# A change to a kernel

A Trainium2 kernel in raw Bass. Each change is traced through the code before it is run; then its result is given, and at the end why.

## The inputs

From the reference program:

~~~python
kernel_name = 'mk_decoder_preln_d1_seqx_r8_a13c59'
~~~

The reference program's inputs, by name, type and shape:

~~~text
x: float32 [4, 256, 256]
itok_BxS_13_99985: int32 [4, 256]
ctx_2048: float32 [4, 256, 256]
L0_attn_wq_codes: float32 [256, 2048]
L0_attn_wq_scales: float32 [8, 2048]
L0_attn_bq: float32 [2048]
L0_attn_wk_codes: float32 [256, 2048]
L0_attn_wk_scales: float32 [8, 2048]
L0_attn_bk: float32 [2048]
L0_attn_wv_codes: float32 [256, 2048]
L0_attn_wv_scales: float32 [8, 2048]
L0_attn_bv: float32 [2048]
L0_attn_wo_codes: float32 [2048, 256]
L0_attn_wo_scales: float32 [64, 256]
L0_attn_bo: float32 [256]
L0_ffn_router_w: float32 [32, 256]
L0_ffn_bias: float32 [32]
L0_ffn_w_gate: float32 [32, 256, 128]
L0_ffn_w_up: float32 [32, 256, 128]
L0_ffn_w_down: float32 [32, 128, 256]
L0_ffn_sw_gate: float32 [256, 128]
L0_ffn_sw_up: float32 [256, 128]
L0_ffn_sw_down: float32 [128, 256]
~~~

## The kernel

This version passes the check below. Parts that the changes do not touch are left out, as marked.

~~~python
from contextlib import ExitStack
import concourse.bass as bass
from concourse import mybir
F32 = mybir.dt.float32
F32R = mybir.dt.float32r
F16 = mybir.dt.float16
BF16 = mybir.dt.bfloat16
U32 = mybir.dt.uint32
I32 = mybir.dt.int32
ALU = mybir.AluOpType
ACT = mybir.ActivationFunctionType
AX = mybir.AxisListType
P = 128
T = 1024
D = 256
NT = T // P
KT = D // P
B, S = 4, 256
H, HD = 16, 128
FEAT = H * HD
QB = 32
G = H // 2
PAIRS = 2 * B
SCALE = float(HD) ** -0.5
EPS = 1e-5
NROUTE = 4
VOCAB = 12500
HALF = 512
NH = T // HALF
NE, TOPK, FI = 32, 4, 128
SLOTS = 128
# ... lines 32 to 39 stand in the diff
H0, VC, H1, WC = 0, 1, 2, 3
def wait(eng, sem, value):
    if isinstance(value, int) and value <= 0:
        return
    eng.wait_ge(sem, value)
def apart(eng):
    eng.nop(nofuse=True)
# ... lines 47 to 59 left out
PREP_SLOTS = {1: H0, 5: VC, 6: H1, 7: WC}
# ... lines 61 to 63 left out
class Plan:
    def __init__(self, g):
        self.g = g
        self.first = isinstance(g, int) and g == 0
        self.last = isinstance(g, int) and g == G - 1
        self.slots = slot_tiles(self.first, self.last)
        n = 0
        self.tiles = []
# ... lines 72 to 88 left out
        kind, m, hp, half = t
        at = {(Q, 0): 0, (K, 0): 1, (Q, 1): 2, (K, 1): 3}[(m, half)] + 1
# ... lines 91 to 113 left out
    def w_tile_number(self, b):
        for s, t, number, pos, place in self.tiles:
            if t[0] == "w" and t[3] == b and s < PAIRS:
# ... lines 117 to 123 stand in the diff
    body(Plan(0))
    with eng.Fori(1, G - 1) as g:
        body(Plan(g))
    body(Plan(G - 1))
def decoder_layer(nc, a, out):
    ctx = ExitStack()
    with ctx:
        def sb(name, shape, dt=F32):
            return ctx.enter_context(nc.sbuf_tensor(name, shape, dt))
        def sem(name):
            return ctx.enter_context(nc.semaphore(name))
        bank = [ctx.enter_context(nc.psum_tensor(f"bank{n}", [P, HALF], F32)) for n in range(8)]
        bS, bP, bO, bJ = bank[0:2], bank[2:4], bank[4:6], bank[6:8]
# ... lines 137 to 142 stand in the diff
        bo_b = sb("bo_b", [P, D])
        b_rows = sb("b_rows", [3 * H, HD])
        b_col = sb("b_col", [P, 3 * H])
        rw_rows = sb("rw_rows", [NE, D])
        rwT = sb("rwT", [P, KT, NE])
        rb = sb("rb", [P, NE])
        sgu = sb("sgu", [P, KT, 2, FI])
        sdn = sb("sdn", [P, D])
        iota_t = sb("iota_t", [P, TILES], F16)
        powers = sb("powers", [1, TILES // PACK, PACK])
        iota_f = sb("iota_f", [NE, NT])
        before = sb("before", [P, P], BF16)
        upto = sb("upto", [NE, NE], BF16)
        ones = sb("ones", [P, P], BF16)
# ... lines 157 to 165 left out
        oT_hi = sb("oT_hi", [P, 2, T], F32R)
# ... lines 167 to 175 stand in the diff
        rinv = sb("rinv", [P, 2, 2])
# ... lines 177 to 179 left out
        sd = sb("sd", [P, NT])
# ... lines 181 to 187 stand in the diff
        hidT = sb("hidT", [P, 2, SLOTS])
# ... lines 189 to 193 left out
        mask = sb("mask", [P, NROUTE, T])
        arena_end = nc.sbuf_base
        cursor = [arena_at]
        def later(name, shape, dt=F32):
            n = {F32: 4, I32: 4, U32: 4, F16: 2, BF16: 2}[dt]
            for m in shape[1:]:
                n *= m
            t = nc.alloc_sbuf_tensor_at(name, shape, dt, offset=cursor[0])
            cursor[0] += -(-n // 32) * 32
            assert cursor[0] <= arena_end
            return t
# ... lines 205 to 221 left out
        tiles_b = later("tiles_b", [NE, P], BF16)
        end_e = later("end_e", [NE, 1])
# ... lines 224 to 229 stand in the diff
        slot_i = later("slot_i", [P, TOPK, NT], I32)
# ... lines 231 to 237 stand in the diff
        source = later("source", [P, TILES], I32)
        src = later("src", [P, STEPS], I32)
        cursor[0] = many_at
# ... lines 241 to 248 stand in the diff
        gu_lo = pT_lo[:, :, :, :].rearrange("p a q k -> p a (q k)")
        zeros = sb("zeros", [1, P], BF16)
        d_x = [sem(f"d_x{half}") for half in range(2)]
        d_b, d_bo, d_ids, d_cw = sem("d_b"), sem("d_bo"), sem("d_ids"), sem("d_cw")
        d_w = [sem(f"d_w{c}") for c in range(4)]
        d_out = sem("d_out")
        p_const = sem("p_const")
        p_mask = sem("p_mask")
# ... lines 257 to 269 left out
        t_o, a_o, v_o = sem("t_o"), sem("a_o"), sem("v_o")
# ... lines 271 to 273 left out
        v_w = sem("v_w")
# ... lines 275 to 279 left out
        d_r, d_sw, d_h = sem("d_r"), sem("d_sw"), sem("d_h")
        d_m = sem("d_m")
        t_rw, v_rw = sem("t_rw"), sem("v_rw")
        a_hf, v_hf = sem("a_hf"), sem("v_hf")
        t_r, a_r, v_r = sem("t_r"), sem("a_r"), sem("v_r")
        t_gu, a_s, v_h = sem("t_gu"), sem("a_s"), sem("v_h")
        t_hT, a_hT, t_dn = sem("t_hT"), sem("a_hT"), sem("t_dn")
        v_sh, a_y = sem("v_sh"), sem("a_y")
# ... lines 288 to 293 stand in the diff
        bX, bG, bH, bY = bank[0:2], bank[2:4], bank[4:6], bank[6:8]
        SH = NT
        h_dram = nc.dram_tensor("h_dram", (T, D), F32, kind="Internal").ap()
        y_dram = nc.dram_tensor("y_dram", (TILES * SLOTS, D), F32, kind="Internal").ap()
        x_rows = a["x"].rearrange("b s d -> (b s) d").rearrange("(t p) d -> p t d", p=P)
        out_rows = out.rearrange("b s d -> (b s) d").rearrange("(t p) d -> p t d", p=P)
# ... lines 300 to 311 stand in the diff
                                      spread(scales[m][kt * 4:kt * 4 + 4, bass.ds(col, HD)])).then_inc(d_w[c], 16)
            elif c == VC:
                col = g * (2 * HD)
                dst_c = st_c[c][:, :, :].rearrange("p (t n) e -> p t (n e)", t=KT)
                dst_s = st_s[c][:, :, :].rearrange("p (t n) e -> p t (n e)", t=KT)
                eng.dma_start(dst_c, codes[V][:, :, bass.ds(col, 2 * HD)]).then_inc(d_w[c], 16)
                for kt in range(KT):
                    eng.dma_start(dst_s[:, kt, :],
                                  spread(scales[V][kt * 4:kt * 4 + 4, bass.ds(col, 2 * HD)])).then_inc(d_w[c], 16)
            else:
                dst_c = st_c[c][:, :, :].rearrange("p (h n) e -> p h (n e)", h=2)
                dst_s = st_s[c][:, :, :].rearrange("p (h n) e -> p h (n e)", h=2)
                eng.dma_start(dst_c, wo_codes[:, bass.ds(g * 2, 2), :]).then_inc(d_w[c], 16)
                for hp in range(2):
                    eng.dma_start(dst_s[:, hp, :],
                                  spread(a["wo_scales"][bass.ds(g * 8 + hp * 4, 4), :])).then_inc(d_w[c], 16)
        DMAS = {H0: 6, VC: 3, H1: 6, WC: 3}
        HT = NT // 2
# ... lines 330 to 333 left out
        def routed(n):
            return n // (NROUTE * KT), n // KT % NROUTE, n % KT
# ... lines 336 to 348 stand in the diff
                for c in chunks:
                    sp.wait_ge(p_wl, g * 4 + 3 + {H0: 1, VC: 2, H1: 3, WC: 4}[c])
                    load_chunk(sp, c, g + (1 if c == WC else 2))
            reload(0, (H0, VC, H1, WC))
# ... lines 353 to 358 stand in the diff
                es = slice(q * EB, (q + 1) * EB)
                gate = a["w_gate"][es, :, :].rearrange("e (t p) i -> p e t i", p=P)
                up = a["w_up"][es, :, :].rearrange("e (t p) i -> p e t i", p=P)
                down = a["w_down"][es, :, :].rearrange("e p d -> p e d")
                gu = moe_w[:, es, 0:2 * D].rearrange("p e (t m) -> p e t m", t=KT)
                for t in range(KT):
                    sp.dma_start(gu[:, :, t, 0:FI], gate[:, :, t, :]).then_inc(d_m, 16)
                    sp.dma_start(gu[:, :, t, FI:2 * FI], up[:, :, t, :]).then_inc(d_m, 16)
                sp.dma_start(moe_w[:, es, 2 * D:EW], down).then_inc(d_m, 16)
            for half in range(2):
# ... lines 369 to 374 stand in the diff
                for u in range(STEPS):
                    sp.wait_ge(a_y, it * STEPS + u + 1)
                    sp.dma_start(y_dram[bass.ds((it * STEPS + u) * SLOTS, SLOTS), :], ysb[:, u, :]).then_inc(d_y[u], 16)
# ... lines 378 to 384 stand in the diff
        def _(pool):
            def prep(c, wm, load_count, free=None):
                wait(pool, d_w[c], load_count)
                pool.tensor_tensor(st_c[c][:, :, :], st_c[c][:, :, :], st_s[c][:, :, :], ALU.mult).then_inc(p_wm, 1)
                wait(pool, p_wm, wm)
                wait(pool, a_wh, wm)
                pool.tensor_tensor(w_lo[c][:, :, :], st_c[c][:, :, :], w_hi[c][:, :, :], ALU.subtract).then_inc(p_wl, 1)
            pool.memset(ident[:, :], 0.0).then_inc(p_const, 1)
            pool.memset(zeros[:, :], 0.0).then_inc(p_const, 1)
# ... lines 394 to 431 stand in the diff
                half, e, ft = routed(n)
                pool.wait_ge(a_z, n + 1)
                pool.tensor_tensor(gact[:, n % 4, :], gact[:, n % 4, :], mask[:, e, half * HALF:(half + 1) * HALF],
                                   ALU.mult).then_inc(p_gm, 1)
# ... lines 436 to 446 left out
            def gathers(it, first):
                for u in range(STEPS):
                    index = source[:, u:u + 1]
                    if not first:
                        wait(pool, t_x, (it - 1) * STEPS + (u + PACK if u % PACK == 0 else u + 1))
                        if u % PACK == 0:
                            pool.tensor_copy(src[:, u:u + PACK], source[:, bass.ds(it * STEPS + u, PACK)]).then_inc(p_src, 1)
                            wait(pool, p_src, (it - 1) * (STEPS // PACK) + u // PACK + 1)
                        apart(pool)
                        index = src[:, u:u + 1]
# ... lines 457 to 470 stand in the diff
            tiles = range(half * HT, (half + 1) * HT)
            hs = slice(half * HT, (half + 1) * HT)
            def statistics():
                for t in tiles:
                    dve.bn_stats(bn[:, t, :], src[:, t, :]).then_inc(v_ln, 1)
            def variances():
                for i, t in enumerate(tiles):
                    dve.wait_ge(v_ln, base + i + 1)
                    dve.bn_aggr(mv[:, t, :], bn[:, t, :]).then_inc(v_ln, 1)
                dve.wait_ge(v_ln, base + 2 * HT)
                dve.tensor_scalar(var[:, hs], mv[:, hs, 1], EPS, None, ALU.add).then_inc(v_ln, 1)
            def reciprocals():
                dve.wait_ge(a_sd, 2 * n + half + 1)
                k = base + 2 * HT + 1
                dve.reciprocal(rstd[:, hs], sd[:, hs]).then_inc(v_ln, 1)
                dve.wait_ge(v_ln, k + 1)
                dve.tensor_tensor(nt1[:, hs], rstd[:, hs], rstd[:, hs], ALU.mult).then_inc(v_ln, 1)
                dve.wait_ge(v_ln, k + 2)
                dve.tensor_tensor(nt1[:, hs], nt1[:, hs], var[:, hs], ALU.mult).then_inc(v_ln, 1)
                dve.wait_ge(v_ln, k + 3)
                dve.tensor_scalar(nt1[:, hs], nt1[:, hs], -0.5, 1.5, ALU.mult, ALU.add).then_inc(v_ln, 1)
                dve.wait_ge(v_ln, k + 4)
                dve.tensor_tensor(rstd[:, hs], rstd[:, hs], nt1[:, hs], ALU.mult).then_inc(v_ln, 1)
                dve.wait_ge(v_ln, k + 5)
            def rows():
                for t in tiles:
                    dve.tensor_scalar(h_row[:, t, :], src[:, t, :], mv[:, t, 0:1], rstd[:, t:t + 1],
                                      ALU.subtract, ALU.mult).then_inc(v_ln, 1)
            return statistics, variances, reciprocals, rows
        def ln_scalar(act, n, half):
            act.wait_ge(v_ln, (2 * n + half) * LN_STEPS + 2 * HT + 1)
            hs = slice(half * HT, (half + 1) * HT)
            act.activation(sd[:, hs], var[:, hs], ACT.Sqrt).then_inc(a_sd, 1)
        def ln_tensor(pe, n, half, banks):
            for kt in range(KT):
                for i in range(HT):
                    t = half * HT + i
                    pe.wait_ge(v_ln, (2 * n + half + 1) * LN_STEPS - HT + i + 1)
                    mm = pe.transpose(banks[kt][:, i * P:i * P + P], h_row[:, t, kt * P:kt * P + P], ident[:, :])
                mm.then_inc(t_ln, 1)
        def ln_high(act, n, half, banks):
            for kt in range(KT):
                act.wait_ge(t_ln, 4 * n + 2 * half + kt + 1)
                act.copy(hT_hi[:, kt, half * HALF:(half + 1) * HALF], banks[kt][:, :]).then_inc(a_ln, 1)
        def ln_low(dve, n, half, banks):
            sl = slice(half * HALF, (half + 1) * HALF)
            for kt in range(KT):
                dve.wait_ge(a_ln, 4 * n + 2 * half + kt + 1)
                dve.tensor_tensor(hT_lo[:, kt, sl], banks[kt][:, :], hT_hi[:, kt, sl], ALU.subtract).then_inc(v_lnlo, 1)
        FIRST = [bank[2:4], bank[4:6]]
        @block.tensor
        def _(pe):
# ... lines 523 to 525 left out
                return pe.matmul(o, l_hi, r_hi, start=False, stop=stop, skip_group_check=share)
# ... lines 527 to 540 stand in the diff
                if pl is not None:
                    which, value = pl.freed(pos)
                    wait(pe, {"qk": v_qk, "v": v_v, "w": v_w, "ctx": v_c}[which], value)
                elif pos >= 2:
                    wait(pe, v_qk, pos - 1)
# ... lines 546 to 602 left out
            def attend(pl, i):
# ... lines 604 to 609 left out
                for kt in range(2):
                    mm = mm3(bO[i % 2][:, 0:S], v_hi[:, 2 * b + kt, hp, :], v_lo[:, 2 * b + kt, hp, :],
# ... lines 612 to 617 stand in the diff
                for i in range(PAIRS + (DRAIN + 1 if pl.last else 0)):
# ... lines 619 to 640 left out
            def post(n):
                half, e, ft = routed(n)
                pe.wait_ge(v_g, n + 1)
                for j in range(4):
                    yb = ENDS[half][j // 2][:, (j % 2) * D:(j % 2) * D + D]
# ... lines 646 to 656 stand in the diff
                    zero(0 if n == 1 else 1)
# ... lines 658 to 660 left out
                    post(n - BEHIND)
# ... lines 662 to 674 stand in the diff
                gate_up(n, None, lambda kt: hT_f[:, kt, n * P:(n + 1) * P])
# ... lines 676 to 720 left out
            for t in range(NT):
                mm = pe.matmul(bank[1][0:NE, 0:1], member[:, t, :], ones[:, 0:1], start=t == 0, stop=t == NT - 1)
            mm.then_inc(t_r, 1)
# ... lines 724 to 726 left out
            pe.matmul(bank[2][0:NE, 0:1], upto[:, :], tiles_b[:, 0:1], start=True, stop=True)
# ... lines 728 to 755 stand in the diff
                        row_turn(j + 1, 0, it + 1)
# ... lines 757 to 763 stand in the diff
                        hidden_turn(u - 1 + STEPS)
# ... lines 765 to 800 stand in the diff
                src = bJ[pos % 2]
# ... lines 802 to 815 left out
                apart(act)
# ... lines 817 to 823 stand in the diff
                        p = pl.pair(i)
                        wait(act, v_max, p + 1)
                        wait(act, t_pT, p - 3 if not (pl.first and i < 4) else 0)
                        for qt in range(2):
                            ex = act.activation(prob[:, i % 4, qt, :], bS[i % 2][:, qt * S:(qt + 1) * S], ACT.Exp,
                                                bias=nmax[:, i % 2, qt:qt + 1], scale=SCALE,
# ... lines 830 to 838 left out
                    if not (pl.first and i < ATTEND) and i < PAIRS + ATTEND:
# ... lines 840 to 846 left out
                        act.activation(oT_hi[:, hp, b * S:(b + 1) * S], bO[j % 2][:, 0:S], ACT.Identity,
# ... lines 848 to 855 stand in the diff
                            kind = {VC: "v", H1: "qk", WC: "w"}[c]
                            wait(act, t_j, [tile[2] for tile in pl.tiles if tile[1][0] == kind and tile[0] < PAIRS][-1] + 1)
# ... lines 858 to 903 left out
            def trip(it, first, last):
                for u in range(STEPS + (2 if last else 0)):
                    j = it * STEPS + u
                    if u < STEPS:
                        silu(u, j + SH)
                    if not (first and u < 1) and u < STEPS + 1:
                        hidden_copy(u - 1 + STEPS, j - 1 + SH)
                    if not (first and u < 2):
                        wait(act, t_dn, j - 1 + SH)
                        s = (u - 2) % STEPS
                        if not first:
                            wait(act, d_y[s], (it + 1 if u >= 2 else it) * 16)
                        act.copy(ysb[:, s, :], bY[u % 2][:, 0:D]).then_inc(a_y, 1)
            trip(0, True, False)
            with act.Fori(1, TRIPS - 1) as it:
                trip(it, False, False)
# ... lines 920 to 935 stand in the diff
                src = bJ[pos % 2]
# ... lines 937 to 951 left out
                else:
                    wait(dve, a_qk, pos + 1 if pl is None else pl.qk_count(t))
                    g_h = 0 if pl is None else (pl.g + (1 if kind == "next" else 0)) * 2 + hp
                    dve.scalar_tensor_tensor(out=qk_lo[:, hp, m, n * HALF:(n + 1) * HALF], in0=src[:, :],
                                             scalar=b_col[:, bass.ds(g_h + m * H, 1)],
# ... lines 957 to 962 stand in the diff
                    if i < PAIRS:
# ... lines 964 to 988 left out
                    if not (pl.first and i < ATTEND) and i < PAIRS + ATTEND:
# ... lines 990 to 993 left out
                        dve.scalar_tensor_tensor(out=oT_lo[:, hp, b * S:(b + 1) * S], in0=bO[j % 2][:, 0:S],
                                                 scalar=b_col[:, bass.ds(head, 1)], in1=oT_hi[:, hp, b * S:(b + 1) * S],
                                                 op0=ALU.add, op1=ALU.subtract).then_inc(v_o, 1)
                    if pl.last and i == PAIRS + 2:
                        dve.wait_ge(v_w, 4 * G - 1)
                        for part in ln_vector(dve, 1, 0, x_acc):
                            part()
# ... lines 1001 to 1011 stand in the diff
            def add_routed(half):
# ... lines 1013 to 1038 left out
            def add_shared(t):
                dve.wait_ge(t_dn, t + 1)
                dve.tensor_tensor(x_acc[:, t, :], bY[t % 2][:, 0:D], x_acc[:, t, :], ALU.add).then_inc(v_sh, 1)
# ... lines 1042 to 1071 left out
            dve.tensor_tensor(member[:, :, :].rearrange("p t e -> p e t"), two[:, :, 0, :], two[:, :, 1, :],
                              ALU.add).then_inc(v_r, 1)
# ... lines 1074 to 1096 stand in the diff
            with nc.allow_low_precision(reason="integers under 2 ** 20"):
                dve.tensor_reduce(packed[:, :], expert[:, :].rearrange("p (w i) -> p w i", i=PACK), AX.X, ALU.add).then_inc(v_r, 1)
# ... lines 1099 to 1109 left out
            own(dve.tensor_tensor(in_tile[:, :, :], iota_tc[:, :, :], part_h[:, 0, :].unsqueeze(1).to_broadcast([P, TILES, CH]),
                                  ALU.is_equal))
# ... lines 1112 to 1117 stand in the diff
            own(dve.tensor_reduce(gain[:, :, :], work[:, :, :, :].rearrange("p e k t -> p k t e"), AX.X, ALU.add))
            own(dve.tensor_reduce(gsum[:, :], gain[:, :, :].rearrange("p k t -> p t k"), AX.X, ALU.add))
# ... lines 1120 to 1126 left out
            def trip(it, last):
                for u in range(STEPS):
                    j = it * STEPS + u
                    if u < STEPS - 1 or not last:
                        row_copy(j + 1, u + 1)
                    product(u, j + SH)
            row_copy(0, 0)
# ... lines 1134 to 1148 stand in the diff
        **{n: f"L0_ffn_{n}" for n in ("router_w", "bias", "w_gate", "w_up", "w_down",
                                      "sw_gate", "sw_up", "sw_down")}}
# ... lines 1151 to 1165 left out
~~~

## The check

Each version is built for the chip and then run in the instruction-level simulator with its race detector on. The run must end, and the outputs must be finite and agree with the reference within bounds. A version can fail by a data race, a semaphore race, a deadlock, NaN or inf, wrong values, a read of memory that it has not written, or a refusal by the build. The simulator fills memory that was never written with NaN and refuses most reads of bytes that still belong to an earlier tile.

## Change 1, to the kernel above

~~~diff
--- before.py
+++ after.py
@@ -32,8 +32,9 @@
 TILES = (T * TOPK + NE * (SLOTS - 1)) // SLOTS + 1
 STEPS = 8
 TRIPS = TILES // STEPS
+LAST = 1
 PACK = 4
-assert TRIPS * STEPS == TILES == 64
+assert TRIPS * STEPS == TILES == 64 and STEPS == 2 * PACK
 CH = TOPK * NT
 EW = 3 * D
 Q, K, V, W = 0, 1, 2, 3
@@ -117,7 +118,7 @@
                 return number
     def weights(self, chunk, ahead):
         if ahead == 0 and self.first and chunk != WC:
-            return {H0: 1, VC: 2, H1: 3}[chunk]
+            return {H0: 1, H1: 2, VC: 3}[chunk]
         base = self.g * 4 + 3 if (ahead or chunk == WC) else (self.g - 1) * 4 + 3
         return base + {H0: 1, VC: 2, H1: 3, WC: 4}[chunk] - (3 if (self.last and chunk == WC and not ahead) else 0)
 def over_groups(eng, body):
@@ -137,6 +138,7 @@
         Z_BANKS = bank[2:6]
         ENDS = [bank[0:2], bank[6:8]]
         ident = sb("ident", [P, P])
+        yg_at = [nc.sbuf_base]
         x_in = sb("x_in", [P, NT, D])
         h_row = sb("h_row", [P, NT, D])
         x_acc = sb("x_acc", [P, NT, D])
@@ -167,9 +169,11 @@
         oT_lo = sb("oT_lo", [P, 2, T], F32R)
         moe_w = nc.alloc_sbuf_tensor_at("moe_w", [P, NE, EW], F32, offset=moe_at)
         assert nc.sbuf_base >= moe_at + NE * EW * 4
+        yg_at.append(nc.sbuf_base)
         prob = sb("prob", [P, 4, 2, S])
         pT_hi = sb("pT_hi", [P, 2, 2, S], F32R)
         pT_lo = sb("pT_lo", [P, 2, 2, S], F32R)
+        yg = [nc.alloc_sbuf_tensor_at(f"yg{n}", [P, 2, NT, D], F32, offset=at) for n, at in enumerate(yg_at)]
         rmax = sb("rmax", [P, 2, 2])
         nmax = sb("nmax", [P, 2, 2])
         rsum = sb("rsum", [P, 2, 2])
@@ -181,7 +185,9 @@
         rstd = sb("rstd", [P, NT])
         nt1 = sb("nt1", [P, NT])
         ids = sb("ids", [P, T], I32)
+        xg_at = nc.sbuf_base
         cw = sb("cw", [P, NROUTE, KT, D])
+        xg_last = nc.alloc_sbuf_tensor_at("xg_last", [P, LAST * STEPS, D], F32, offset=xg_at)
         hT_f = cw[:, :, :, :].rearrange("p (k a) t d -> p k (a t d)", k=KT)
         sg = sb("sg", [P, 2, FI])
         hid = sb("hid", [P, 2, FI])
@@ -224,6 +230,7 @@
         past = later("past", [NE, TILES], BF16)
         expert = later("expert", [1, TILES])
         packed = later("packed", [1, TILES // PACK], I32)
+        used = later("used", [1, 1], I32)
         base = later("base", [P, NE])
         place = later("place", [P, NE, NT])
         slot_f = later("slot_f", [P, TOPK, NT])
@@ -231,7 +238,6 @@
         part_i = later("part_i", [P, 2, CH], I32)
         part_h = later("part_h", [P, 2, CH], F16)
         in_tile = later("in_tile", [P, TILES, CH], F16)
-        in_slot_at = cursor[0]
         in_slot = later("in_slot", [P, SLOTS, CH], F16)
         gain = later("gain", [P, TOPK, NT])
         gsum = later("gsum", [P, NT])
@@ -241,8 +247,6 @@
         xT = later("xT", [P, 2, D])
         xg = later("xg", [P, STEPS, D])
         ysb = later("ysb", [P, STEPS, D])
-        cursor[0] = in_slot_at
-        yg = later("yg", [P, NT, D])
         gact = x_in[:, :, :].rearrange("p (a t) d -> p a (t d)", a=4)
         gm = prob[:, :, :, :].rearrange("p a q k -> p a (q k)")
         gu_hi = pT_hi[:, :, :, :].rearrange("p a q k -> p a (q k)")
@@ -288,6 +292,8 @@
         t_x, v_x = sem("t_x"), sem("v_x")
         d_g = [sem(f"d_g{u}") for u in range(STEPS)]
         d_y = [sem(f"d_y{u}") for u in range(STEPS)]
+        d_spare = sem("d_spare")
+        d_gl = [sem(f"d_gl{n}") for n in range(LAST * STEPS)]
         d_yg = [sem(f"d_yg{t}") for t in range(NT)]
         v_own = sem("v_own")
         p_src, v_cmb = sem("p_src"), sem("v_cmb")
@@ -300,12 +306,13 @@
         codes = [a[f"w{n}_codes"].rearrange("(t p) n -> p t n", p=P) for n in "qkv"]
         scales = [a[f"w{n}_scales"] for n in "qkv"]
         wo_codes = a["wo_codes"].rearrange("(h p) n -> p h n", p=P)
-        def load_chunk(eng, c, g):
+        def load_chunk(eng, c, g, parts=(Q, K)):
             def spread(rows):
                 return rows.unsqueeze(1).to_broadcast([rows.shape[0], QB, rows.shape[1]])
             if c in (H0, H1):
                 col = g * (2 * HD) + (0 if c == H0 else HD)
-                for j, m in enumerate((Q, K)):
+                for m in parts:
+                    j = (Q, K).index(m)
                     eng.dma_start(st_c[c][:, KT * j:KT * j + KT, :], codes[m][:, :, bass.ds(col, HD)]).then_inc(d_w[c], 16)
                     for kt in range(KT):
                         eng.dma_start(st_s[c][:, KT * j + kt, :],
@@ -336,13 +343,17 @@
         block = ctx.enter_context(nc.Block())
         @block.sync
         def _(sp):
-            for half in range(2):
+            def load_x(eng, half):
                 ts = slice(half * HT, (half + 1) * HT)
-                sp.dma_start(x_in[:, ts, :], x_rows[:, ts, :]).then_inc(d_x[half], 16)
-            for c in (H0, VC, H1):
-                load_chunk(sp, c, 0)
+                eng.dma_start(x_in[:, ts, :], x_rows[:, ts, :]).then_inc(d_x[half], 16)
+            load_x(sp, 0)
+            load_chunk(sp, H0, 0, (Q,))
+            load_x(sp, 1)
+            load_chunk(sp, H1, 0)
+            load_chunk(sp, VC, 0)
             load_chunk(sp, WC, 0)
-            for c, n in ((H0, 1), (VC, 2), (H1, 3)):
+            sp.dma_start(bo_b[:, :], a["bo"].unsqueeze(0).to_broadcast([P, D])).then_inc(d_bo, 16)
+            for c, n in ((H0, 1), (H1, 2), (VC, 3)):
                 sp.wait_ge(p_wl, n)
                 load_chunk(sp, c, 1)
             def reload(g, chunks):
@@ -353,6 +364,9 @@
             with sp.Fori(1, G - 2) as g:
                 reload(g, (H0, VC, H1, WC))
             reload(G - 2, (WC,))
+            spare = y_dram[T * TOPK:TILES * SLOTS, :].rearrange("(n r) d -> n r d", r=T)
+            for n in range(TILES * SLOTS // T - TOPK):
+                sp.dma_start(spare[n], a["x"].rearrange("b s d -> (b s) d")).then_inc(d_spare, 16)
             sp.wait_ge(v_w, 4 * G + 1)
             EB = NE // 4
             for q in range(4):
@@ -369,6 +383,7 @@
                 ts = slice(half * HT, (half + 1) * HT)
                 sp.wait_ge(v_ln, (4 + half + 1) * LN_STEPS)
                 sp.dma_start(h_dram.rearrange("(t p) d -> p t d", p=P)[:, ts, :], h_row[:, ts, :]).then_inc(d_h, 16)
+            sp.wait_ge(d_spare, 16 * (TILES * SLOTS // T - TOPK))
             for u in range(STEPS):
                 sp.sem_inc(d_y[u], 16)
             def store(it):
@@ -378,7 +393,7 @@
             with sp.Fori(0, TRIPS) as it:
                 store(it)
             for t in range(0, NT, 2):
-                sp.wait_ge(v_cmb, (TOPK - 1) * NT + t + 2)
+                sp.wait_ge(v_cmb, (t + 2) * TOPK)
                 sp.dma_start(out_rows[:, t:t + 2, :], x_acc[:, t:t + 2, :]).then_inc(d_out, 16)
             sp.wait_ge(d_out, 16 * (NT // 2))
         @block.gpsimd
@@ -394,38 +409,47 @@
             pool.wait_ge(p_const, 2)
             pool.affine_select(out=ident[:, :], in_=ident[:, :], compare_op=ALU.not_equal, fill=1.0,
                                base=0, pattern=[[-1, P]], channel_multiplier=1).then_inc(p_const, 1)
-            for n, c in enumerate((H0, VC, H1)):
+            for n, c in enumerate((H0, H1, VC)):
                 prep(c, n + 1, 16 * DMAS[c])
-            for half in range(2):
-                pool.wait_ge(d_x[half], 16)
-            pool.wait_ge(d_bo, 16)
-            pool.tensor_tensor(x_acc[:, :, :], x_in[:, :, :],
-                               bo_b[:, :].unsqueeze(1).to_broadcast([P, NT, D]), ALU.add).then_inc(v_w, 1)
-            pool.wait_ge(d_ids, 16)
-            per = VOCAB // NROUTE
-            for e in range(NROUTE):
-                pool.tensor_scalar(mask[:, e, :], ids[:, :], float(per * e) if e else float(per), None,
-                                   ALU.is_ge if e else ALU.is_lt).then_inc(p_mask, 1)
-            pool.wait_ge(p_mask, NROUTE)
-            for e in range(1, NROUTE - 1):
-                pool.tensor_tensor(mask[:, e, :], mask[:, e, :], mask[:, e + 1, :], ALU.subtract).then_inc(p_mask, 1)
-            pool.iota(iota_t[:, :], pattern=[[1, TILES]], base=0, channel_multiplier=0,
-                      allow_small_or_imprecise_dtypes=True).then_inc(p_const, 1)
-            pool.iota(iota_f[:, :], pattern=[[SLOTS, NT]], base=0, channel_multiplier=0,
-                      allow_small_or_imprecise_dtypes=True).then_inc(p_const, 1)
-            pool.memset(ones[:, :], 1.0).then_inc(p_const, 1)
-            for i in range(PACK):
-                pool.memset(powers[:, :, i:i + 1], float(NE ** i)).then_inc(p_const, 1)
-            pool.wait_ge(p_const, 6 + PACK)
-            pool.affine_select(out=before[:, :], in_=ones[:, :], compare_op=ALU.is_gt, fill=0.0,
-                               base=0, pattern=[[1, P]], channel_multiplier=-1).then_inc(p_const, 1)
-            pool.affine_select(out=upto[:, :], in_=ones[0:NE, 0:NE], compare_op=ALU.is_ge, fill=0.0,
-                               base=0, pattern=[[1, NE]], channel_multiplier=-1).then_inc(p_const, 1)
+            def add_bias():
+                for half in range(2):
+                    pool.wait_ge(d_x[half], 16)
+                pool.wait_ge(d_bo, 16)
+                pool.tensor_tensor(x_acc[:, :, :], x_in[:, :, :],
+                                   bo_b[:, :].unsqueeze(1).to_broadcast([P, NT, D]), ALU.add).then_inc(v_w, 1)
+            def masks():
+                pool.wait_ge(d_ids, 16)
+                per = VOCAB // NROUTE
+                for e in range(NROUTE):
+                    pool.tensor_scalar(mask[:, e, :], ids[:, :], float(per * e) if e else float(per), None,
+                                       ALU.is_ge if e else ALU.is_lt).then_inc(p_mask, 1)
+                pool.wait_ge(p_mask, NROUTE)
+                for e in range(1, NROUTE - 1):
+                    pool.tensor_tensor(mask[:, e, :], mask[:, e, :], mask[:, e + 1, :], ALU.subtract).then_inc(p_mask, 1)
+            def constants():
+                pool.iota(iota_t[:, :], pattern=[[1, TILES]], base=0, channel_multiplier=0,
+                          allow_small_or_imprecise_dtypes=True).then_inc(p_const, 1)
+                pool.iota(iota_f[:, :], pattern=[[SLOTS, NT]], base=0, channel_multiplier=0,
+                          allow_small_or_imprecise_dtypes=True).then_inc(p_const, 1)
+                pool.memset(ones[:, :], 1.0).then_inc(p_const, 1)
+                for i in range(PACK):
+                    pool.memset(powers[:, :, i:i + 1], float(NE ** i)).then_inc(p_const, 1)
+                pool.wait_ge(p_const, 6 + PACK)
+                pool.affine_select(out=before[:, :], in_=ones[:, :], compare_op=ALU.is_gt, fill=0.0,
+                                   base=0, pattern=[[1, P]], channel_multiplier=-1).then_inc(p_const, 1)
+                pool.affine_select(out=upto[:, :], in_=ones[0:NE, 0:NE], compare_op=ALU.is_ge, fill=0.0,
+                                   base=0, pattern=[[1, NE]], channel_multiplier=-1).then_inc(p_const, 1)
             def body(pl):
                 g = pl.g
+                if pl.last:
+                    masks()
                 for c in ((WC,) if pl.last else (H0, VC, H1, WC)):
                     ahead = 0 if c == WC else 1
                     prep(c, pl.weights(c, ahead), (g + ahead) * (16 * DMAS[c]) + 16 * DMAS[c])
+                    if pl.first and c == H0:
+                        add_bias()
+                    if pl.first and c == WC:
+                        constants()
             over_groups(pool, body)
             pool.wait_ge(p_mask, 2 * NROUTE - 2)
             for n in range(RSTEPS):
@@ -457,14 +481,20 @@
                     pool.indirect_dma_start(out=xg[:, u, :], out_offset=None, in_=h_dram,
                                             in_offset=bass.IndirectOffsetOnAxis(ap=index, axis=0)).then_inc(d_g[u], 16)
             gathers(0, True)
-            with pool.Fori(1, TRIPS) as it:
+            with pool.Fori(1, TRIPS - LAST) as it:
                 gathers(it, False)
+            pool.wait_ge(t_gu, SH)
+            for n in range(LAST * STEPS):
+                index = source[:, (TRIPS - LAST) * STEPS + n:(TRIPS - LAST) * STEPS + n + 1]
+                pool.indirect_dma_start(out=xg_last[:, n, :], out_offset=None, in_=h_dram,
+                                        in_offset=bass.IndirectOffsetOnAxis(ap=index, axis=0)).then_inc(d_gl[n], 16)
+            tiles = pool.value_load(used[0:1, 0:1], min_val=1, max_val=TILES)
             for u in range(STEPS):
-                pool.wait_ge(d_y[u], 16 * TRIPS + 16)
-            for k in range(TOPK):
-                for t in range(NT):
-                    wait(pool, v_cmb, (k - 1) * NT + t + 1)
-                    pool.indirect_dma_start(out=yg[:, t, :], out_offset=None, in_=y_dram,
+                pool.wait_ge(d_y[u], (tiles + (STEPS - 1 - u)) // STEPS * 16 + 16)
+            apart(pool)
+            for t in range(NT):
+                for k in range(TOPK):
+                    pool.indirect_dma_start(out=yg[k // 2][:, k % 2, t, :], out_offset=None, in_=y_dram,
                                             in_offset=bass.IndirectOffsetOnAxis(ap=slot_i[:, k, t:t + 1], axis=0)).then_inc(d_yg[t], 16)
         def ln_vector(dve, n, half, src):
             base = (2 * n + half) * LN_STEPS
@@ -527,14 +557,8 @@
             pe.wait_ge(p_const, 3)
             pe.wait_ge(d_b, 16 * 3)
             pe.transpose(bJ[0][:, 0:3 * H], b_rows[:, :], ident[0:3 * H, 0:3 * H]).then_inc(t_b, 1)
-            pe.wait_ge(d_r, 32)
-            for kt in range(KT):
-                mm = pe.transpose(bJ[1][:, kt * NE:(kt + 1) * NE], rw_rows[:, kt * P:(kt + 1) * P], ident[0:NE, 0:NE])
-            mm.then_inc(t_rw, 1)
-            for half in range(2):
-                ln_tensor(pe, 0, half, FIRST[half])
+            ln_tensor(pe, 0, 0, FIRST[0])
             pe.wait_ge(v_b, 1)
-            pe.wait_ge(v_rw, 1)
             def proj_tile(pl, tile, number, pos, final=False):
                 kind, m, hp, n = tile
                 o = bJ[pos % 2]
@@ -612,6 +636,8 @@
                              pT_hi[:, i % 2, kt, :], pT_lo[:, i % 2, kt, :], kt == 0, kt == 1)
                 mm.then_inc(t_o, 1)
             for pos, t in enumerate(PRO_TILES):
+                if pos == 2:
+                    ln_tensor(pe, 0, 1, FIRST[1])
                 pe.wait_ge(v_lnlo, 2 + 2 * t[3])
                 proj_tile(None, t, pos, pos)
             def body(pl):
@@ -646,11 +672,18 @@
                     mm = mm3(yb, gu_hi[:, n % 2, j * P:(j + 1) * P], gu_lo[:, n % 2, j * P:(j + 1) * P],
                              cT_hi[:, e, ft, :], cT_lo[:, e, ft, :], False, e == NROUTE - 1 and ft == KT - 1, True)
                 mm.then_inc(t_y, 1)
+            pe.wait_ge(d_r, 32)
+            pe.wait_ge(v_o, G * PAIRS)
+            for kt in range(KT):
+                mm = pe.transpose(bank[5][:, kt * NE:(kt + 1) * NE], rw_rows[:, kt * P:(kt + 1) * P], ident[0:NE, 0:NE])
+            mm.then_inc(t_rw, 1)
             pe.wait_ge(v_c, NROUTE)
             ln_tensor(pe, 1, 0, ENDS[0])
             for n in range(RSTEPS + BEHIND):
                 if n % (RSTEPS // 2) == 0 and n < RSTEPS:
                     pe.wait_ge(v_lnlo, 6 if n == 0 else 8)
+                if n == 3:
+                    pe.wait_ge(v_rw, 1)
                 if n < RSTEPS:
                     pre(n)
                 if n in (1, RSTEPS // 2 + 1):
@@ -662,13 +695,13 @@
             def gate_up(n, e, xT_of):
                 for kt in range(KT):
                     w = sgu[:, kt, :, :].rearrange("p a i -> p (a i)") if e is None else \
-                        moe_w[:, :, :].rearrange("p e m -> p (e m)")[:, bass.ds(e * EW + kt * 2 * FI, 2 * FI)]
+                        moe_w[:, :, :].rearrange("p e m -> p (e m)")[:, bass.ds(e + kt * 2 * FI, 2 * FI)]
                     mm = pe.matmul(bG[n % 2][:, 0:2 * FI], xT_of(kt), w, start=kt == 0, stop=kt == KT - 1)
                 mm.then_inc(t_gu, 1)
             def hidden_turn(n):
                 pe.transpose(bH[n % 2][:, 0:SLOTS], hid[:, n % 2, :], ident[:, :]).then_inc(t_hT, 1)
             def down(n, e):
-                w = moe_w[:, :, :].rearrange("p e m -> p (e m)")[:, bass.ds(e * EW + 2 * D, D)]
+                w = moe_w[:, :, :].rearrange("p e m -> p (e m)")[:, bass.ds(e + 2 * D, D)]
                 pe.matmul(bY[n % 2][:, 0:D], hidT[:, n % 2, :], w, start=True, stop=True).then_inc(t_dn, 1)
             def shared_gate_up(n):
                 wait(pe, v_h, n - 1)
@@ -728,28 +761,39 @@
             pe.matmul(bank[3][:, 0:NE], tiles_b[:, :], before[0:NE, 0:NE], start=True, stop=True).then_inc(t_r, 1)
             shared_down(SH - 1)
             pe.wait_ge(v_r, R_PAST)
-            pe.matmul(bank[1][0:1, 0:TILES], ones[0:NE, 0:1], past[:, :], start=True, stop=True).then_inc(t_r, 1)
+            pe.matmul(bank[1][0:1, 0:TILES], ones[0:NE, 0:1], past[:, :], start=True, stop=True)
+            pe.matmul(bank[1][0:1, TILES:TILES + 1], ones[0:NE, 0:1], tiles_b[:, 0:1], start=True, stop=True).then_inc(t_r, 1)
             pe.wait_ge(v_r, R_HOT)
             for c in range(CH):
                 mm = pe.matmul(bank[0][:, 0:TILES], in_slot[:, :, c], in_tile[:, :, c], start=c == 0, stop=c == CH - 1)
             mm.then_inc(t_r, 1)
-            def experts(word):
+            at = [pe.alloc_register(f"at{i}") for i in range(STEPS)]
+            def load_experts(word, first):
                 apart(pe)
                 v = pe.value_load(packed[0:1, bass.ds(word, 1)], min_val=0, max_val=NE ** PACK - 1)
-                return [pe.snap((v // (NE ** i)) % NE) for i in range(PACK)]
+                for i in range(PACK):
+                    pe.reg_mov(at[first + i], (v // NE ** i % NE) * EW)
+            def column(tile):
+                return pe.snap(at[tile % STEPS], min_val=0, max_val=(NE - 1) * EW)
             def row_turn(j, u, it):
-                wait(pe, d_g[u], it * 16 + 16)
+                if isinstance(it, int) and it >= TRIPS - LAST:
+                    n = j - (TRIPS - LAST) * STEPS
+                    pe.wait_ge(d_gl[n], 16)
+                    rows = xg_last[:, n, :]
+                else:
+                    wait(pe, d_g[u], it * 16 + 16)
+                    rows = xg[:, u, :]
                 wait(pe, v_x, j - 1)
                 for kt in range(KT):
-                    mm = pe.transpose(bX[u % 2][:, kt * SLOTS:(kt + 1) * SLOTS], xg[:, u, kt * P:(kt + 1) * P], ident[:, :])
+                    mm = pe.transpose(bX[u % 2][:, kt * SLOTS:(kt + 1) * SLOTS], rows[:, kt * P:(kt + 1) * P], ident[:, :])
                 mm.then_inc(t_x, 1)
             def trip(it, first, last):
-                words = STEPS // PACK
-                es = [0] * PACK if first else experts(it * words - 1)
                 for u in range(STEPS + (2 if last else 0)):
                     j = it * STEPS + u
-                    if u < STEPS and u % PACK == 0:
-                        es += experts(it * words + u // PACK)
+                    if u == 2:
+                        load_experts(it * 2 + 1, PACK)
+                    if u == PACK + 2 and not last:
+                        load_experts(it * 2 + 2, 0)
                     if u < STEPS - 1:
                         row_turn(j + 1, u + 1, it)
                     elif u == STEPS - 1 and not last:
@@ -757,7 +801,7 @@
                     if u < STEPS:
                         wait(pe, v_x, j + 1)
                         wait(pe, v_h, j - 1 + SH)
-                        gate_up(u, es[PACK + u], lambda kt: xT[:, u % 2, kt * SLOTS:(kt + 1) * SLOTS])
+                        gate_up(u, column(u), lambda kt: xT[:, u % 2, kt * SLOTS:(kt + 1) * SLOTS])
                     if not (first and u < 1) and u < STEPS + 1:
                         wait(pe, v_h, j + SH)
                         wait(pe, a_hT, j - 2 + SH)
@@ -765,36 +809,30 @@
                     if not (first and u < 2):
                         wait(pe, a_hT, j - 1 + SH)
                         wait(pe, a_y, 0 if first and u < 4 else j - 3)
-                        down(u - 2 + STEPS, es[PACK + u - 2])
+                        down(u - 2 + STEPS, column(u - 2))
             pe.wait_ge(v_r, R_SOURCE)
             pe.wait_ge(v_sh, SH)
             pe.wait_ge(d_m, 16 * 20)
+            load_experts(0, 0)
             row_turn(0, 0, 0)
             trip(0, True, False)
-            with pe.Fori(1, TRIPS - 1) as it:
+            with pe.Fori(1, TRIPS - LAST - 1) as it:
                 trip(it, False, False)
-            trip(TRIPS - 1, False, True)
+            for it in range(TRIPS - LAST - 1, TRIPS):
+                trip(it, False, it == TRIPS - 1)
         @block.scalar
         def _(act):
+            load_chunk(act, H0, 0, (K,))
             for n, nm in enumerate(("bq", "bk", "bv")):
                 act.dma_start(b_rows[n * H:(n + 1) * H, :], a[nm].rearrange("(h d) -> h d", d=HD)).then_inc(d_b, 16)
-            act.dma_start(bo_b[:, :], a["bo"].unsqueeze(0).to_broadcast([P, D])).then_inc(d_bo, 16)
-            act.dma_start(ids[:, :], a["tok"].rearrange("b s -> (b s)").unsqueeze(0).to_broadcast([P, T])).then_inc(d_ids, 16)
-            act.dma_start(rw_rows[:, :], a["router_w"]).then_inc(d_r, 16)
-            act.dma_start(rb[:, :], a["bias"].unsqueeze(0).to_broadcast([P, NE])).then_inc(d_r, 16)
-            act.dma_start(sgu[:, :, 0, :], a["sw_gate"].rearrange("(t p) i -> p t i", p=P)).then_inc(d_sw, 16)
-            act.dma_start(sgu[:, :, 1, :], a["sw_up"].rearrange("(t p) i -> p t i", p=P)).then_inc(d_sw, 16)
-            act.dma_start(sdn[:, :], a["sw_down"]).then_inc(d_sw, 16)
-            act.dma_start(cw[:, :, :, :], a["ctx"].rearrange("e (t p) d -> p e t d", p=P)).then_inc(d_cw, 16)
             def weights_high(c, count):
                 wait(act, p_wm, count)
                 act.copy(w_hi[c][:, :, :], st_c[c][:, :, :]).then_inc(a_wh, 1)
-            for half in range(2):
-                ln_scalar(act, 0, half)
-            for n, c in enumerate((H0, VC, H1)):
-                weights_high(c, n + 1)
-            for half in range(2):
-                ln_high(act, 0, half, FIRST[half])
+            ln_scalar(act, 0, 0)
+            weights_high(H0, 1)
+            ln_scalar(act, 0, 1)
+            ln_high(act, 0, 0, FIRST[0])
+            weights_high(H1, 2)
             act.wait_ge(v_b, 1)
             def proj_high(pl, t, number, pos):
                 kind, m, hp, n = t
@@ -817,7 +855,17 @@
                 act.activation(qk_hi[:, hp, m, n * HALF:(n + 1) * HALF], src[:, :], ACT.Identity,
                                bias=b_col[:, bass.ds(g_h + m * H, 1)]).then_inc(a_qk, 1)
             for pos, t in enumerate(PRO_TILES):
+                if pos == 2:
+                    ln_high(act, 0, 1, FIRST[1])
                 proj_high(None, t, pos, pos)
+            weights_high(VC, 3)
+            act.dma_start(ids[:, :], a["tok"].rearrange("b s -> (b s)").unsqueeze(0).to_broadcast([P, T])).then_inc(d_ids, 16)
+            act.dma_start(rw_rows[:, :], a["router_w"]).then_inc(d_r, 16)
+            act.dma_start(rb[:, :], a["bias"].unsqueeze(0).to_broadcast([P, NE])).then_inc(d_r, 16)
+            act.dma_start(sgu[:, :, 0, :], a["sw_gate"].rearrange("(t p) i -> p t i", p=P)).then_inc(d_sw, 16)
+            act.dma_start(sgu[:, :, 1, :], a["sw_up"].rearrange("(t p) i -> p t i", p=P)).then_inc(d_sw, 16)
+            act.dma_start(sdn[:, :], a["sw_down"]).then_inc(d_sw, 16)
+            act.dma_start(cw[:, :, :, :], a["ctx"].rearrange("e (t p) d -> p e t d", p=P)).then_inc(d_cw, 16)
             def body(pl):
                 for i in range(PAIRS + (DRAIN + 1 if pl.last else 0)):
                     if i < PAIRS:
@@ -848,8 +896,8 @@
                                        bias=b_col[:, bass.ds(head, 1)]).then_inc(a_o, 1)
                     for t, number, pos, final in pl.of_slot(i, 1):
                         proj_high(pl, t, number, pos)
-                    if i in PREP_SLOTS and not (pl.last and i != 7):
-                        c = PREP_SLOTS[i]
+                    if (i in PREP_SLOTS and not pl.last) or (i == PAIRS - 2 and pl.last):
+                        c = WC if pl.last else PREP_SLOTS[i]
                         if c == H0:
                             wait(act, t_j, pl.tiles[0][2])
                         elif c != WC or not pl.first:
@@ -920,16 +968,18 @@
             trip(TRIPS - 1, False, True)
         @block.vector
         def _(dve):
-            for half in range(2):
-                dve.wait_ge(d_x[half], 16)
-                for part in ln_vector(dve, 0, half, x_in):
-                    part()
+            dve.wait_ge(d_x[0], 16)
+            for part in ln_vector(dve, 0, 0, x_in):
+                part()
             dve.wait_ge(t_b, 1)
             dve.tensor_copy(b_col[:, :], bJ[0][:, 0:3 * H]).then_inc(v_b, 1)
-            dve.wait_ge(t_rw, 1)
-            dve.tensor_copy(rwT[:, :, :].rearrange("p k e -> p (k e)"), bJ[1][:, 0:KT * NE]).then_inc(v_rw, 1)
-            for half in range(2):
-                ln_low(dve, 0, half, FIRST[half])
+            dve.wait_ge(d_x[1], 16)
+            statistics, variances, reciprocals, rows = ln_vector(dve, 0, 1, x_in)
+            statistics()
+            variances()
+            ln_low(dve, 0, 0, FIRST[0])
+            reciprocals()
+            rows()
             dve.wait_ge(v_b, 1)
             def proj_low(pl, t, number, pos, final=False):
                 kind, m, hp, n = t
@@ -957,6 +1007,8 @@
                                              in1=qk_hi[:, hp, m, n * HALF:(n + 1) * HALF],
                                              op0=ALU.add, op1=ALU.subtract).then_inc(v_qk, 1)
             for pos, t in enumerate(PRO_TILES):
+                if pos == 2:
+                    ln_low(dve, 0, 1, FIRST[1])
                 proj_low(None, t, pos, pos)
             def body(pl):
                 for i in range(PAIRS + (DRAIN + 2 if pl.last else 0)):
@@ -1001,11 +1053,13 @@
             over_groups(dve, body)
             statistics, variances, reciprocals, rows = ln_vector(dve, 1, 1, x_acc)
             dve.wait_ge(v_w, 4 * G + 1)
+            ln_low(dve, 1, 0, ENDS[0])
             statistics()
-            ln_low(dve, 1, 0, ENDS[0])
             variances()
             reciprocals()
             rows()
+            dve.wait_ge(t_rw, 1)
+            dve.tensor_copy(rwT[:, :, :].rearrange("p k e -> p (k e)"), bank[5][:, 0:KT * NE]).then_inc(v_rw, 1)
             def routed_low(n):
                 dve.wait_ge(a_g, n + 1)
                 dve.tensor_tensor(gu_lo[:, n % 2, :], gm[:, n % 4, :], gu_hi[:, n % 2, :], ALU.subtract).then_inc(v_g, 1)
@@ -1074,23 +1128,22 @@
             for t in (2, 3):
                 add_shared(t)
                 product(t + 4, t + 4)
-            add_shared(4)
-            add_shared(5)
             dve.wait_ge(p_const, 8 + PACK)
             dve.wait_ge(t_r, 2)
             own(dve.tensor_copy(count[:, :], bank[1][0:NE, 0:1]))
             own(dve.tensor_scalar(over[:, :], iota_f[:, :], count[:, 0:1], None, ALU.is_lt))
             own(dve.tensor_reduce(tiles_e[:, :], over[:, :], AX.X, ALU.add))
             dve.tensor_scalar(tiles_b[:, :], ones[0:NE, :], tiles_e[:, 0:1], None, ALU.mult).then_inc(v_r, 1)
-            add_shared(6)
+            add_shared(4)
+            add_shared(5)
             dve.wait_ge(t_r, 3)
             own(dve.tensor_copy(end_e[:, :], bank[2][0:NE, 0:1]))
             dve.tensor_scalar(past[:, :], iota_t[0:NE, :], end_e[:, 0:1], None, ALU.is_ge).then_inc(v_r, 1)
             own(dve.tensor_scalar(base[:, :], bank[3][:, 0:NE], float(SLOTS), None, ALU.mult))
             own(dve.tensor_tensor(place[:, :, :].rearrange("p e t -> p t e"), bank[0][:, 0:NT * NE].rearrange("p (t e) -> p t e", e=NE),
                                   base[:, :].unsqueeze(1).to_broadcast([P, NT, NE]), ALU.add))
-            add_shared(7)
             dve.wait_ge(t_r, 4)
+            dve.tensor_copy(used[:, :], bank[1][0:1, TILES:TILES + 1])
             own(dve.tensor_scalar(expert[:, :], bank[1][0:1, 0:TILES], float(NE - 1), None, ALU.min))
             own(dve.tensor_tensor(expert[:, :].rearrange("p (w i) -> p w i", i=PACK), expert[:, :].rearrange("p (w i) -> p w i", i=PACK),
                                   powers[:, :, :], ALU.mult))
@@ -1112,6 +1165,8 @@
             dve.tensor_tensor(in_tile[:, :, :], in_tile[:, :, :], tok_id[:, :, :], ALU.mult).then_inc(v_r, 1)
             dve.wait_ge(t_r, 5)
             dve.tensor_copy(source[:, :], bank[0][:, 0:TILES]).then_inc(v_r, 1)
+            add_shared(6)
+            add_shared(7)
             own(dve.tensor_tensor(work[:, :, :, :], hot[:, :, :, :],
                                   score[:, :, :].rearrange("p t e -> p e t").unsqueeze(2).to_broadcast([P, NE, TOPK, NT]),
                                   ALU.mult))
@@ -1134,15 +1189,13 @@
             with dve.Fori(0, TRIPS - 1) as it:
                 trip(it, False)
             trip(TRIPS - 1, True)
-            for k in range(TOPK):
-                for t in range(NT):
-                    dve.wait_ge(d_yg[t], k * 16 + 16)
-                    if k == 0:
-                        dve.wait_ge(v_sh, t + 1)
-                    else:
-                        dve.wait_ge(v_cmb, (k - 1) * NT + t + 1)
-                    dve.scalar_tensor_tensor(out=x_acc[:, t, :], in0=yg[:, t, :], scalar=gain[:, k, t:t + 1],
-                                             in1=x_acc[:, t, :], op0=ALU.mult, op1=ALU.add).then_inc(v_cmb, 1)
+            dve.wait_ge(v_sh, NT)
+            for t in range(NT):
+                dve.wait_ge(d_yg[t], TOPK * 16)
+                for k in range(TOPK):
+                    ins = dve.scalar_tensor_tensor(out=x_acc[:, t, :], in0=yg[k // 2][:, k % 2, t, :], scalar=gain[:, k, t:t + 1],
+                                                   in1=x_acc[:, t, :], op0=ALU.mult, op1=ALU.add).then_inc(v_cmb, 1)
+                    dve.wait_ge(v_cmb, t * TOPK + k + 1)
 _INS = {"x": "x", "tok": "itok_BxS_13_99985", "ctx": "ctx_2048",
         **{n: f"L0_attn_{n}" for n in ("wq_codes", "wq_scales", "bq", "wk_codes", "wk_scales", "bk",
                                        "wv_codes", "wv_scales", "bv", "wo_codes", "wo_scales", "bo")},
~~~

### Trace

1. The diff, in order.
- `LAST = 1`, and an assert `STEPS == 2 * PACK` (8 = 2*4).
- `weights` for group 0: H0 1, H1 2, VC 3.
- `yg` becomes two tensors at `yg_at`, over x_in/h_row and prob/pT. `xg_last` lies over `cw`. `used` is new. `d_spare` and `d_gl[8]` are new semaphores.
- `load_chunk` gains `parts`. The sync queue loads x half 0, H0 Q, x half 1, H1, VC, WC, bo. ACT loads H0 K.
- The sync queue fills the spare rows of `y_dram` and waits on `d_spare` before `sem_inc(d_y[u])`. The output wait becomes `(t + 2) * TOPK`.
- Pool: prep order H0, H1, VC. `add_bias`, `constants` and `masks` move into the groups. The last trip gathers into `xg_last`. The y gathers wait on a runtime tile count.
- PE: half 1 of the first norm moves to `pos == 2`. Router transposes move to bank 5. Expert columns are held in registers `at`. The last two trips are unrolled.
- ACT and DVE: matching reorders, WC at slot 6 in the last group, moved `add_shared`, and a token-major combine.

2. Front loads. Does `d_w[H0]` still reach its count? Sync issues Q (1+2 DMAs) and ACT issues K (3), so 6*16 = 96 = `16 * DMAS[H0]`. The second H0 load follows `sp.wait_ge(p_wl, 1)`, so no increment of the next round mixes in. H1 reloads at p_wl 2 and VC at 3, in line with Pool's new order and with `weights`.

3. Startup deadlock? ACT runs `ln_scalar(0,0)`, `weights_high(H0,1)`, `ln_scalar(0,1)`, `ln_high(0,0)`. DVE runs half 0, the b_col copy, statistics and variances of half 1, then `ln_low(0,0)`. `ln_scalar(0,1)` needs only half 1's variances, which precede `ln_low`. `reciprocals` then waits `a_sd` 2, given before `ln_high(0,0)`. ACT's `weights_high(H1,2)` needs p_wm 2, which needs a_wh 1. At positions 0 and 1 the PE needs v_lnlo 2 if those tiles are half 0, as the `at` table Q0, K0, Q1, K1 gives. At `pos == 2` all three engines handle half 1 in matching order. VC's high part follows the prologue, and on the PE its p_wl 3 is needed only in group 0. No cycle.

4. Bias and constants. `add_bias` follows Pool's H0 prep in group 0; that prep needs ACT at slot 1 (`H0: 1 -> slot 1`). Could a w tile touch x_acc earlier? It needs WC at p_wl 0*4+3+4 = 7, which Pool gives after `add_bias`. Constants reach p_const 3+3+4 = 10 = `6 + PACK`, then 12, which DVE waits for. PE reads of `ones` come after later p_wl waits on the same Pool stream. The masks run at the last group's start, and p_mask still totals 4+2 = `2 * NROUTE - 2`.

5. WC in the last group: p_wl is 3+28+1 = 32, and `weights` gives 28+3+4-3 = 32. ACT now runs it at i = 6 and waits for the last w tile with slot below 8. The slot table is left out; a tile in slot 7 would still need PE to reach it without ACT's slot 7. The printed lines show no such need, so no cycle is shown.

6. Router transposes use `bank[5]`, which is bO[1]. `pe.wait_ge(v_o, G * PAIRS)` covers all 64 attention outputs, and DVE's last read follows ACT's oT_hi write. Z_BANKS = bank[2:6] also holds bank 5: when is it overwritten? `if n == 3: pe.wait_ge(v_rw, 1)` comes before `pre(3)`, the turn that would reach the fourth Z bank under rotation; `pre`'s bank line is left out. DVE copies after `ln_low(1,0)`, whose PE transposes go to banks 0 and 1 after the router's. The DVE order still has `ln_low` ahead of variances, as before.

7. Expert registers. `load_experts(0, 0)` fills at[0..3]. Trip it, u=2 loads word 2*it+1 into at[4..7]; the old at[6], at[7] were last used by `down(u - 2)` at u=0 and 1. At u=6, word 2*it+2 goes to at[0..3]; tile 3's down was at u=5. Last word: 7*2+1 = 15 of 16. Maximum column 31*768 = 23808, and +512+256 = 24576 = NE*EW. In bounds.

8. Trips on PE: 0, loop 1..5, then 6 and 7. Pool's loop covers 1..6. Row turn into trip 6 waits `d_g[0]` at 6*16+16 = 112 = 7 gathers. Into trip 7, n = 56-56 = 0 up to 7 on `d_gl[n]`. `xg_last` is 8*256*4 = 8192 bytes, exactly `cw` (4*2*256*4). Its other name `hT_f` feeds shared gate_up; `pool.wait_ge(t_gu, SH)` closes all 8.

9. `yg` pieces are 2*8*256*4 = 16384 bytes. The first covers x_in and h_row (8192 each), stopping at x_acc. The second covers prob 8192, pT_hi 4096, pT_lo 4096. The writers are late Pool gathers; h_row's store is covered by the h_dram gathers, and gm/gu readers on PE precede the trips. `gact` is routed-phase only.

10. `used`: two matmuls write bank 1 columns 0..63 and 64, each `start=True`. The second clears written bits only, not data, as the Trainium skill's PSUM page states, and nothing accumulates. The DVE copy has no increment. Does Pool's `value_load` have an order? Later DVE instructions raise v_r up to the source copy, gated by several v_own and t_r waits, and Pool's gathers use `source` far later. The Trainium skill's ScalarE/VectorE queues are strict FIFO and the pipe drains between operations, so the copy has ended by then. It lies between `packed` and `slot_i`, both of which live as long.

11. Y threshold: tile j goes to d_y[j % 8]; tiles with remainder u number ceil((tiles-u)/8) = (tiles+7-u)//8, plus 16 from `sem_inc`. For tiles=33: u=0 gives 5, u=1 gives 4. Right. Increments on one d_y[u] are serial, since ACT waits d_y before refilling ysb.

12. Do stores of unused tiles race with the gathers? Rows gathered come from `slot_i`, all below tiles*128; later stores write rows at or above it. By bytes they are disjoint. Unwritten spare rows are filled first: 8192-4096 = 4 blocks of 1024, ended by the `d_spare` wait before any store. A detector taking the whole `in_=y_dram` as read would object; nothing printed says it does.

13. Combine: d_yg[t] reaches 64 = TOPK*16 and DVE waits for all of it. Each accumulate waits v_cmb t*4+k+1. The output of tiles t, t+1 waits (t+2)*4. `add_shared(6)` and `(7)` still precede `v_sh >= NT`; PE's `shared_down` pacing uses v_sh/bY parity in left-out lines.

14. Forecast: counts, aliases and order close. The riskiest access is the early y gather beside later stores; the `d_y` threshold with tile-disjoint rows closes it. The remaining doubt is how widely the race detector takes that gather.

Verdict before the run: it passes the check (chance of passing: 66 in 100).

### Result

The version passed the check.

## Why change 1 passed

A near version failed with a data race:

~~~text
RaceCondition: Single-core race (core 0)
WRITE(xg_last_52) without proper synchronization with prior op READ(sg) which is DVE instruction #879, but this WRITE is only synchronized with DVE instructions through #875. The current op is SDMA packets on SWDGE queue 0 (qPoolDynamic) engines 0,1,2,3,4,5,6,7,8,9,10,11,12,13,14,15 (#56 on engine 0).
Prior Instruction I-6287 : DVE TensorTensor wait:S[t_hT]>=R[DVE_tmp_6267] out=[dt.float32@hid_set:[[256, 128], [1, 128]]] in=[dt.float32@bank2_set+128:[[512, 128], [1, 128]], dt.float32@sg_set:[[256, 128], [1, 128]]] op=AluOpType.mult  update:S[v_h]++1
[cut]
~~~

From that version to this one:

~~~diff
--- before.py
+++ after.py
@@ -33,5 +33,5 @@
 STEPS = 8
 TRIPS = TILES // STEPS
-LAST = 2
+LAST = 1
 PACK = 4
 assert TRIPS * STEPS == TILES == 64 and STEPS == 2 * PACK
@@ -293,4 +293,5 @@
         d_g = [sem(f"d_g{u}") for u in range(STEPS)]
         d_y = [sem(f"d_y{u}") for u in range(STEPS)]
+        d_spare = sem("d_spare")
         d_gl = [sem(f"d_gl{n}") for n in range(LAST * STEPS)]
         d_yg = [sem(f"d_yg{t}") for t in range(NT)]
@@ -364,4 +365,7 @@
                 reload(g, (H0, VC, H1, WC))
             reload(G - 2, (WC,))
+            spare = y_dram[T * TOPK:TILES * SLOTS, :].rearrange("(n r) d -> n r d", r=T)
+            for n in range(TILES * SLOTS // T - TOPK):
+                sp.dma_start(spare[n], a["x"].rearrange("b s d -> (b s) d")).then_inc(d_spare, 16)
             sp.wait_ge(v_w, 4 * G + 1)
             EB = NE // 4
@@ -380,4 +384,5 @@
                 sp.wait_ge(v_ln, (4 + half + 1) * LN_STEPS)
                 sp.dma_start(h_dram.rearrange("(t p) d -> p t d", p=P)[:, ts, :], h_row[:, ts, :]).then_inc(d_h, 16)
+            sp.wait_ge(d_spare, 16 * (TILES * SLOTS // T - TOPK))
             for u in range(STEPS):
                 sp.sem_inc(d_y[u], 16)
~~~

The place that could most easily have broken is the reach of `xg_last`, allocated at `xg_at`, the address of `cw`. It holds `LAST * STEPS` rows of `D` floats per partition. With `LAST = 1` that is 8 × 256 × 4 = 8192 bytes, and `cw` is 4 × 2 × 256 × 4 = 8192 bytes, so it ends where `sg` begins. The other name of those bytes, `hT_f`, is read in the printed lines by the eight shared `gate_up` calls, two matmuls each, and `pool.wait_ge(t_gu, SH)` with `SH` = 8 orders the gathers after them.

With `LAST = 2` the tensor is 16384 bytes. Its second half covers `sg`, `hid` and `hidT` (1024 bytes each) and more after them. Expert trips still use those buffers, and `t_gu` at 8 says nothing about them. The message names this pair: WRITE `xg_last_52` against READ(`sg`) by DVE #879, a multiply into `hid` that updates `v_h`, with the write ordered only through #875.

`LAST = 1` removes that overlap. The `d_spare` hunks do not bear on this pair; the near version without them but with `LAST = 1` is not run. The deciding rule, that a write over live bytes needs proper synchronization with another engine's prior read of them, comes from the message; the sizes come from the code.

On a chip. No chip run of this version is shown, and a pass in the simulator leaves that open.

The trace in hindsight. The forecast was right. Step 8 decided it: 8192 bytes, "exactly `cw`", plus the `t_gu` wait, which is the spot where the near version broke.

Step 10 is false in "the pipe drains between operations, so the copy has ended by then": the VectorE page says the DRAIN is not a data-visibility fence. The later `v_r` increments carry that order instead; the `own` helper is left out. Step 9 puts the readers of `gm` on PE, but the printed reader is `routed_low` on DVE; PE reads `gu_hi` and `gu_lo`, in `post`, after waiting on the `v_g` that `routed_low` raises.

Steps 5, 6, 9 and 13 rested partly on left-out lines: the slot table, `pre`, the gathers' `d_h` wait and `shared_down`. The pass settles, in the simulator, step 12's doubt about the early `y_dram` gather beside later stores.

To carry over. When a new tensor is allocated over an old one's address, multiply out its full extent against that old tensor; past the end it meets neighbours, here `sg` and `hid`, that the wait for the old tensor's readers does not cover.
